# A change to a kernel

A Trainium2 kernel in Tile. Each change is traced through the code before it is run; then its result is given, and at the end why.

## The inputs

From the reference program:

~~~python
kernel_name = 'mk_conv_seq_d2_conv_nhwc64_547b87'
~~~

The reference program's inputs, by name, type and shape:

~~~text
x: float32 [8, 32, 32, 64]
L0_conv_W_curv: float32 [64, 64]
L0_conv_b_curv: float32 [64]
L0_conv_fn_gamma: float32 [64]
L0_conv_fn_beta: float32 [64]
L0_conv_W_det: float32 [64, 64]
L0_conv_b_det: float32 [64]
L0_conv_dw1: float32 [3, 3, 1, 64]
L0_conv_dw2: float32 [3, 3, 1, 64]
L0_conv_bn_gamma: float32 [64]
L0_conv_bn_beta: float32 [64]
L0_conv_W_coeff: float32 [128, 4]
L0_conv_b_coeff: float32 [4]
L0_conv_generators: float32 [4, 64, 64]
L0_conv_W_geo: float32 [384, 64]
L0_conv_b_geo: float32 [64]
L0_conv_W_hol: float32 [3, 64]
L0_conv_b_hol: float32 [64]
L0_conv_W_gate: float32 [64, 64]
L0_conv_b_gate: float32 [64]
L0_conv_layer_scale: float32 [64]
L1_conv_W_curv: float32 [64, 64]
L1_conv_b_curv: float32 [64]
L1_conv_fn_gamma: float32 [64]
L1_conv_fn_beta: float32 [64]
L1_conv_W_det: float32 [64, 64]
L1_conv_b_det: float32 [64]
L1_conv_dw1: float32 [3, 3, 1, 64]
L1_conv_dw2: float32 [3, 3, 1, 64]
L1_conv_bn_gamma: float32 [64]
L1_conv_bn_beta: float32 [64]
L1_conv_W_coeff: float32 [128, 4]
L1_conv_b_coeff: float32 [4]
L1_conv_generators: float32 [4, 64, 64]
L1_conv_W_geo: float32 [384, 64]
L1_conv_b_geo: float32 [64]
L1_conv_W_hol: float32 [3, 64]
L1_conv_b_hol: float32 [64]
L1_conv_W_gate: float32 [64, 64]
L1_conv_b_gate: float32 [64]
L1_conv_layer_scale: float32 [64]
~~~

## The kernel

This version passes the check below. Lines that stand in the diff are not repeated here, as marked.

~~~python
from contextlib import ExitStack
import concourse.bass as bass
import concourse.tile as tile
from concourse import mybir
from concourse._compat import with_exitstack
F32 = mybir.dt.float32
AF = mybir.ActivationFunctionType
ALU = mybir.AluOpType
B, HH, WW, D = 8, 32, 32, 64
S = HH * WW
NB = B // 2
CH = 512
G = 4
SHIFTS = (1, 2, 4)
EPS = 1e-6
P = 128
NW = 341
O1, O2, O3, O4 = 1, 5, 21, 85
VW = NW + 16
MT = ((0, 128), (128, 128), (256, 85))
M_GEO, M_GEOR, M_GN, M_GT, M_END = 6, 12, 15, 19, 23
NRAW = M_END * 64 + 8
B_CURV, B_DET, B_R, B_GATE, B_GEO, B_G, B_END = 0, 1, 2, 5, 6, 10, 14
(V_BCURV, V_GAMMA, V_BETA, V_BDET, V_BR, V_BNG, V_BNB, V_BGEO, V_BHOL, V_BGATE, V_LS, V_WH0) = (
    0, 1, 2, 3, 4, 7, 8, 9, 10, 11, 12, 13)
V_DW1, V_DW2, V_END = 14, 23, 32
C_ID, C_CEN, C_SEL, C_MV, C_MC, C_IDH, C_END = 0, 128, 256, 768, 770, 772, 804
K_MV, K_MC, K_IDH, K_END = 256, 258, 260, 292
# ... lines 29 to 34 stand in the diff
    dram = ctx.enter_context(tc.tile_pool(name="dram", bufs=2, space=bass.MemoryType.DRAM))
    ps = ctx.enter_context(tc.tile_pool(name="ps", bufs=5, space=bass.MemoryType.PSUM))
    acc = ctx.enter_context(tc.tile_pool(name="acc", bufs=3, space=bass.MemoryType.PSUM))
    counter = [0]
    def name(s):
        counter[0] += 1
        return f"{s}_{counter[0]}"
    def bank(s="ps"):
        return ps.tile([P, CH], F32, tag="ps", name=name(s))
    def small(s):
        return work.tile([P, CH], F32, tag="small", name=name(s), bufs=12)
# ... lines 46 to 73 stand in the diff
        return t[:, 1 + c * 16 : 17 + c * 16, 1 : WW + 1]
    def img(ap):
        return ap.rearrange("p (r w) -> p r w", w=WW)
    xr = x.rearrange("(h c p n) d -> c p h n d", h=2, c=2 * NB, p=P)
    outr = out.rearrange("(h c p n) d -> c p h (n d)", h=2, c=2 * NB, p=P)
# ... lines 79 to 99 stand in the diff
        L = Layer()
        rawt = wide(f"raw{li}")
        raw = rawt.rearrange("p g n -> p (g n)")[:, 0:NRAW]
# ... lines 103 to 123 stand in the diff
        kr = small("kr")[:, 0:192].rearrange("p (s d) -> p s d", s=3)
        tt(kk, geo[:, 1], m[:, M_GEOR : M_GEOR + 3], ALU.subtract)
# ... lines 126 to 256 stand in the diff
            )
# ... lines 258 to 270 stand in the diff
            xk = cols(q, c)
# ... lines 272 to 313 stand in the diff
        xn = [rows(XN, c) for c in range(2)]
        pd = [bank(), bank()]
        halves([(pd[c], L.bd[:, B_DET], xn[c], c, True, True) for c in range(2)])
# ... lines 317 to 393 stand in the diff
            )
        return u
    def apply(L, us, flips, more=()):
        pa = [bank(), bank()]
        for g in range(G):
            halves([(pa[c], L.bd[:, B_G + g], us[c][:, g], flips[c], g == 0, g == G - 1 and not more)
                    for c in range(2)])
        for i, pair in enumerate(more):
            halves([(pa[c], ident_on_halves, pair[c][0], pair[c][1], False, i == len(more) - 1) for c in range(2)])
        return pa
# ... lines 404 to 415 stand in the diff
            ct[:, 0:10, bs].unsqueeze(3).to_broadcast([P, 10, 4, 4]),
            ct[:, 1:11, bs].unsqueeze(2).to_broadcast([P, 10, 4, 4]),
            ALU.mult,
# ... lines 419 to 425 stand in the diff
        t2 = small("t2v")[:, 0:128].rearrange("p (j a b) -> p j a b", j=8, a=4)
        tt(
            t2,
            a1.unsqueeze(3).to_broadcast([P, 8, 4, 4]),
            b1.unsqueeze(2).to_broadcast([P, 8, 4, 4]),
            ALU.mult,
        )
        v2 = v[:, 0:8, O2:O3]
        tt(v2, a2, b2, ALU.add)
        tt(v2, v2, t2.rearrange("p j a b -> p j (a b)"), ALU.add)
        v3 = v[:, 0:8, O3:O4]
        tt(
            v3.rearrange("p j (a b) -> p j a b", a=4),
            a1.unsqueeze(3).to_broadcast([P, 8, 4, 16]),
            b2.unsqueeze(2).to_broadcast([P, 8, 4, 16]),
            ALU.mult,
        )
        t3 = small("t3v")
        tt(
            t3.rearrange("p (j a b) -> p j a b", j=8, b=4),
            a2.unsqueeze(3).to_broadcast([P, 8, 16, 4]),
            b1.unsqueeze(2).to_broadcast([P, 8, 16, 4]),
            ALU.mult,
        )
        tt(v3, v3, t3.rearrange("p (j c) -> p j c", j=8), ALU.add)
        tt(
            v[:, 0:8, O4:NW].rearrange("p j (a b) -> p j a b", a=16),
            a2.unsqueeze(3).to_broadcast([P, 8, 16, 16]),
            b2.unsqueeze(2).to_broadcast([P, 8, 16, 16]),
            ALU.mult,
# ... lines 456 to 482 stand in the diff
        for h in range(2):
# ... lines 484 to 570 stand in the diff
    for q in range(1, NB):
        load_chunk(q, 0)
        load_chunk(q, 1)
# ... lines 574 to 587 stand in the diff
    half = np.kron(np.eye(2), np.ones((64, 64)))
    c[:, C_CEN : C_CEN + 128] = np.eye(128) - half / 64
    for q in range(4):
        for h in range(2):
            for g in range(4):
                c[32 * q + 4 * h + g, C_SEL + g * 128 + h * 64 : C_SEL + g * 128 + (h + 1) * 64] = 1.0
    for h in range(2):
        c[h * 64 : (h + 1) * 64, C_MV + h] = 1.0 / 64
        c[h * 64 : (h + 1) * 64, C_MC + h] = 0.01 / 64
        for j in range(32):
            c[h * 64 + h * 32 + j, C_IDH + j] = 1.0
    return c
def _layer(np, inputs, li):
    w = {k[len(f"L{li}_conv_") :]: np.asarray(v) for k, v in inputs.items() if k.startswith(f"L{li}_conv_")}
    geo = w["W_geo"].reshape(6, 64, 64)
    mats = [w["W_curv"], w["W_det"]] + [np.roll(w["W_det"], s, axis=1) for s in SHIFTS] + [w["W_gate"]]
    mats += list(geo) + [np.roll(geo[2 * i + 1], s, axis=0) for i, s in enumerate(SHIFTS)]
    mats += list(w["generators"]) + [g.T for g in w["generators"]]
    mats += [w["W_coeff"][:64], w["W_coeff"][64:]]
    pack = np.concatenate(mats, axis=1)
    vecs = [w["b_curv"], w["fn_gamma"], w["fn_beta"], w["b_det"]] + [np.roll(w["b_det"], s) for s in SHIFTS]
    vecs += [w[n] for n in ("bn_gamma", "bn_beta", "b_geo", "b_hol", "b_gate", "layer_scale")] + [w["W_hol"][0]]
    vec = np.concatenate(
        [np.stack(vecs, axis=1), w["dw1"].reshape(9, 64).T, w["dw2"].reshape(9, 64).T], axis=1
    )
    bco = np.zeros((P, 1), np.float32)
    for q in range(4):
        for h in range(2):
            bco[32 * q + 4 * h : 32 * q + 4 * h + 4, 0] = w["b_coeff"]
    return {"pack": pack, "vec": vec, "whol": w["W_hol"].reshape(192), "bco": bco}
def kernel(**inputs):
    import numpy as _np
    import concourse.bacc as _bacc
    import concourse.tile as _tile
    from concourse import mybir as _mybir
    from concourse.bass_utils import run_bass_kernel_spmd as _run
    nc = _bacc.Bacc("TRN2", target_bir_lowering=False, num_devices=1)
    arrays = {}
    def given(name, a):
        a = _np.ascontiguousarray(a)
        arrays[name] = a
        return nc.dram_tensor(name, a.shape, _mybir.dt.from_np(a.dtype), kind="ExternalInput").ap()
    x = given("in_x", _np.asarray(inputs["x"]).reshape(B * S, D))
    consts = given("in_const", _constants(_np))
    layers = [_layer(_np, inputs, li) for li in range(2)]
    args = [[given(f"in_{n}{li}", w[n]) for li, w in enumerate(layers)] for n in ("pack", "vec", "whol", "bco")]
    out = nc.dram_tensor("out_0", (B * S, D), _mybir.dt.float32, kind="ExternalOutput").ap()
    with _tile.TileContext(nc) as tc:
        conv_seq_kernel(tc, x, consts, *args, out)
    r = _run(nc, [arrays], core_ids=[0])
    return _np.asarray(r.results[0]["out_0"]).reshape(B, HH, WW, D)
~~~

## The check

Each version is built for the chip and then run in the instruction-level simulator with its race detector on. The run must end, and the outputs must be finite and agree with the reference within bounds. A version can fail by a data race, a semaphore race, a deadlock, NaN or inf, wrong values, a read of memory that it has not written, or a refusal by the build. The simulator fills memory that was never written with NaN and refuses most reads of bytes that still belong to an earlier tile. Tile gives a tile its slot at its first write; tiles of one tag take their slots in the order in which the code first writes them, while other ready work may be reordered; a deadlock over slots is found when the kernel is built.

## Change 1, to the kernel above

~~~diff
--- before.py
+++ after.py
@@ -29,6 +29,14 @@
 @with_exitstack
 def conv_seq_kernel(ctx: ExitStack, tc: tile.TileContext, x, consts, packs, vecs, whols, bcoefs, out):
     nc = tc.nc
+    class InOrder:
+        def __init__(self, engine):
+            self.engine = engine
+        def __getattr__(self, op):
+            def issue(*args, **kwargs):
+                return tc.keep_in_program_order(getattr(self.engine, op)(*args, **kwargs))
+            return issue
+    pe, dve, act, pool, sp = (InOrder(e) for e in (nc.tensor, nc.vector, nc.scalar, nc.gpsimd, nc.sync))
     keep = ctx.enter_context(tc.tile_pool(name="keep", bufs=1))
     lay = ctx.enter_context(tc.tile_pool(name="lay", bufs=2))
     work = ctx.enter_context(tc.tile_pool(name="work", bufs=2))
@@ -46,28 +54,28 @@
     def wide(s):
         return work.tile([P, G, CH], F32, tag="wide", name=name(s), bufs=4)
     cst = keep.tile([P, K_END], F32, tag="cst", name="cst")
-    nc.sync.dma_start(cst[:, 0:256], consts[:, 0:256])
-    nc.scalar.dma_start(cst[:, 256:K_END], consts[:, C_MV:C_END])
+    sp.dma_start(cst[:, 0:256], consts[:, 0:256])
+    act.dma_start(cst[:, 256:K_END], consts[:, C_MV:C_END])
     ident = cst[:, C_ID : C_ID + 128]
     center = cst[:, C_CEN : C_CEN + 128]
     eps_t = keep.tile([P, 1], F32, tag="eps", name="eps_t")
-    nc.vector.memset(eps_t, EPS)
+    dve.memset(eps_t, EPS)
     mv = keep.tile([P, 2, 32], F32, tag="mv", name="mv")
-    nc.vector.memset(mv, 0.0)
+    dve.memset(mv, 0.0)
     sel = keep.tile([P, 4, 128], F32, tag="sel", name="sel")
-    nc.vector.memset(sel, 0.0)
+    dve.memset(sel, 0.0)
     for i in range(4):
-        nc.scalar.dma_start(sel[32 * i : 32 * i + 32, i, :], consts[32 * i : 32 * i + 32, C_SEL : C_SEL + 128])
+        act.dma_start(sel[32 * i : 32 * i + 32, i, :], consts[32 * i : 32 * i + 32, C_SEL : C_SEL + 128])
     for i in range(2):
-        nc.vector.tensor_copy(mv[:, i, 0:8:4], cst[:, K_MV + 2 * i : K_MV + 2 * i + 2])
+        dve.tensor_copy(mv[:, i, 0:8:4], cst[:, K_MV + 2 * i : K_MV + 2 * i + 2])
     X = keep.tile([P, NB * S], F32, tag="X", name="X")
     XNs = [keep.tile([P, HH + 2, WW + 2], F32, tag=f"XN{i}", name=f"XN{i}") for i in range(2)]
     Y1s = [keep.tile([P, HH + 2, WW + 2], F32, tag=f"Y{i}", name=f"Y{i}") for i in range(2)]
     for t in XNs + Y1s:
-        nc.gpsimd.memset(t[:, 0, :], 0.0)
-        nc.gpsimd.memset(t[:, HH + 1, :], 0.0)
-        nc.gpsimd.memset(t[:, 1 : HH + 1, 0], 0.0)
-        nc.gpsimd.memset(t[:, 1 : HH + 1, WW + 1], 0.0)
+        pool.memset(t[:, 0, :], 0.0)
+        pool.memset(t[:, HH + 1, :], 0.0)
+        pool.memset(t[:, 1 : HH + 1, 0], 0.0)
+        pool.memset(t[:, 1 : HH + 1, WW + 1], 0.0)
     def cols(q, c):
         return X[:, q * S + c * CH : q * S + (c + 1) * CH]
     def rows(t, c):
@@ -79,21 +87,21 @@
     def load_chunk(q, c):
         xin = work.tile([P, 4, 2, 64], F32, tag="small", name=name("xin"), bufs=12)
         for h in range(2):
-            (nc.sync, nc.scalar)[h].dma_start(xin[:, :, h, :], xr[2 * q + c, :, h])
+            (sp, act)[h].dma_start(xin[:, :, h, :], xr[2 * q + c, :, h])
         pt = bank()
         for n in range(4):
-            nc.tensor.transpose(pt[:, n * 128 : (n + 1) * 128], xin[:, n].rearrange("p h d -> p (h d)"), ident)
-        nc.vector.tensor_copy(
+            pe.transpose(pt[:, n * 128 : (n + 1) * 128], xin[:, n].rearrange("p h d -> p (h d)"), ident)
+        dve.tensor_copy(
             cols(q, c).rearrange("p (t n) -> p n t", n=4), pt.rearrange("p (n t) -> p n t", n=4)
         )
     def store_chunk(q, c):
         pt = bank()
         xv = cols(q, c).rearrange("p (t n) -> p n t", n=4)
         for n in range(4):
-            nc.tensor.transpose(pt[:, n * 128 : (n + 1) * 128], xv[:, n, :], ident)
+            pe.transpose(pt[:, n * 128 : (n + 1) * 128], xv[:, n, :], ident)
         yo = work.tile([P, 2, 256], F32, tag="small", name=name("yo"), bufs=12)
-        nc.scalar.copy(yo.rearrange("p h (n d) -> p h n d", n=4), pt.rearrange("p (n h d) -> p h n d", n=4, h=2))
-        nc.sync.dma_start(outr[2 * q + c], yo)
+        act.copy(yo.rearrange("p h (n d) -> p h n d", n=4), pt.rearrange("p (n h d) -> p h n d", n=4, h=2))
+        sp.dma_start(outr[2 * q + c], yo)
     class Layer:
         pass
     def prepare(li):
@@ -103,21 +111,21 @@
         vec = lay.tile([P, V_END], F32, tag="vec", name=f"vec{li}")
         rolled = small(f"rolled{li}")[:, 0:384].rearrange("p (s t d) -> p s t d", s=3, t=2)
         for h in range(2):
-            nc.sync.dma_start(raw[h * 64 : (h + 1) * 64, :], packs[li])
-            nc.scalar.dma_start(vec[h * 64 : (h + 1) * 64, :], vecs[li])
+            sp.dma_start(raw[h * 64 : (h + 1) * 64, :], packs[li])
+            act.dma_start(vec[h * 64 : (h + 1) * 64, :], vecs[li])
             for i, s in enumerate(SHIFTS):
                 g = packs[li][:, (M_GEO + 2 * i) * 64 : (M_GEO + 2 * i + 2) * 64].rearrange("p (t d) -> p t d", t=2)
-                nc.scalar.dma_start(rolled[h * 64 : h * 64 + 64 - s, i], g[s:64])
-                nc.scalar.dma_start(rolled[h * 64 + 64 - s : (h + 1) * 64, i], g[0:s])
+                act.dma_start(rolled[h * 64 : h * 64 + 64 - s, i], g[s:64])
+                act.dma_start(rolled[h * 64 + 64 - s : (h + 1) * 64, i], g[0:s])
         wh = lay.tile([P, 192], F32, tag="wh", name=f"wh{li}")
-        nc.scalar.dma_start(wh, whols[li].partition_broadcast(P))
+        act.dma_start(wh, whols[li].partition_broadcast(P))
         bco = lay.tile([8, 1], F32, tag="bco", name=f"bco{li}")
-        nc.scalar.dma_start(bco, bcoefs[li][0:8])
+        act.dma_start(bco, bcoefs[li][0:8])
         m = raw[:, 0 : M_END * 64].rearrange("p (m d) -> p m d", d=64)
         bd = lay.tile([P, B_END, 64], F32, tag="bd", name=f"bd{li}")
-        tt = nc.vector.tensor_tensor
-        nc.scalar.copy(bd[:, B_CURV : B_DET + 1], m[:, 0:2])
-        nc.scalar.copy(bd[:, B_GATE], m[:, 5])
+        tt = dve.tensor_tensor
+        act.copy(bd[:, B_CURV : B_DET + 1], m[:, 0:2])
+        act.copy(bd[:, B_GATE], m[:, 5])
         tt(bd[:, B_R : B_R + 3], m[:, 2:5], m[:, 1:2].to_broadcast([P, 3, 64]), ALU.add)
         geo = m[:, M_GEO : M_GEO + 6].rearrange("p (s t) d -> p t s d", t=2)
         kk = small("kk")[:, 0:192].rearrange("p (s d) -> p s d", s=3)
@@ -126,131 +134,128 @@
         tt(kk, kk, geo[:, 0], ALU.add)
         tt(kr, rolled[:, :, 1], geo[:, 1], ALU.subtract)
         tt(kr, kr, rolled[:, :, 0], ALU.add)
-        nc.vector.tensor_scalar_mul(bd[:, B_GEO : B_GEO + 3], kk, 0.5)
+        dve.tensor_scalar_mul(bd[:, B_GEO : B_GEO + 3], kk, 0.5)
         tt(kr, kr, kk, ALU.add)
         tt(kr[:, 0], kr[:, 0], kr[:, 1], ALU.add)
         tt(kr[:, 0], kr[:, 0], kr[:, 2], ALU.add)
-        nc.vector.tensor_scalar_mul(bd[:, B_GEO + 3], kr[:, 0], -0.5)
+        dve.tensor_scalar_mul(bd[:, B_GEO + 3], kr[:, 0], -0.5)
         ga = small("ga")[:, 0:256].rearrange("p (g d) -> p g d", g=G)
         tt(ga, m[:, M_GT : M_GT + G], m[:, M_GN : M_GN + G], ALU.subtract)
-        nc.vector.tensor_scalar_mul(bd[:, B_G : B_G + G], ga, 0.1)
+        dve.tensor_scalar_mul(bd[:, B_G : B_G + G], ga, 0.1)
         gw = lay.tile([P, G, 64], F32, tag="gw", name=f"gw{li}")
-        nc.vector.tensor_scalar_mul(gw, ga, -0.1)
+        dve.tensor_scalar_mul(gw, ga, -0.1)
         co = lay.tile([P, 3, 8], F32, tag="co", name=f"co{li}")
-        nc.vector.memset(co, 0.0)
+        dve.memset(co, 0.0)
         for h in range(2):
             r = slice(h * 64, (h + 1) * 64)
             for f in range(2):
                 o = 4 * (h ^ f)
-                nc.scalar.copy(co[r, f, o : o + 4], raw[r, M_END * 64 : M_END * 64 + 4])
-            nc.vector.tensor_scalar_mul(
+                act.copy(co[r, f, o : o + 4], raw[r, M_END * 64 : M_END * 64 + 4])
+            dve.tensor_scalar_mul(
                 co[r, 2, 4 * h : 4 * h + 4], raw[r, M_END * 64 + 4 : M_END * 64 + 8], 0.1
             )
         br = lay.tile([P, 3], F32, tag="br", name=f"br{li}")
         tt(br, vec[:, V_BR : V_BR + 3], vec[:, V_BDET : V_BDET + 1].to_broadcast([P, 3]), ALU.add)
         dw2 = lay.tile([P, 9], F32, tag="dw2", name=f"dw2_{li}")
-        nc.vector.tensor_scalar_mul(dw2, vec[:, V_DW2 : V_DW2 + 9], vec[:, V_BNG : V_BNG + 1])
+        dve.tensor_scalar_mul(dw2, vec[:, V_DW2 : V_DW2 + 9], vec[:, V_BNG : V_BNG + 1])
         hbc = lay.tile([P, 1], F32, tag="hbc", name=f"hbc{li}")
         tt(hbc, vec[:, V_BHOL : V_BHOL + 1], vec[:, V_BGEO : V_BGEO + 1], ALU.add)
         tt(hbc, hbc, vec[:, V_WH0 : V_WH0 + 1], ALU.add)
-        nc.vector.tensor_scalar_mul(wh, wh, 1.0 / (S * D))
+        dve.tensor_scalar_mul(wh, wh, 1.0 / (S * D))
         wh4 = lay.tile([P, 64], F32, tag="wh4", name=f"wh4_{li}")
-        nc.vector.tensor_scalar_mul(wh4, wh[:, 64:128], 0.5)
+        dve.tensor_scalar_mul(wh4, wh[:, 64:128], 0.5)
         L.vec, L.wh, L.wh4, L.bco, L.bd, L.co, L.gw, L.dw2, L.hbc, L.br = vec, wh, wh4, bco, bd, co, gw, dw2, hbc, br
         return L
     def v1(L, i):
         return L.vec[:, i : i + 1]
     def halves(specs):
-        first = True
         for h in range(2):
             for o, wt, mov, flip, start, stop in specs:
                 r = slice(h * 64, (h + 1) * 64)
                 t = (h ^ flip) * 64
-                ins = nc.tensor.matmul(o[t : t + 64], wt[r], mov[r], start=start, stop=stop)
-                if not first:
-                    tc.keep_in_program_order(ins)
-                first = False
-    def words(L):
+                pe.matmul(o[t : t + 64], wt[r], mov[r], start=start, stop=stop)
+    def evacuate(dst, src):
+        counter[0] += 1
+        if counter[0] % 2:
+            act.copy(dst, src)
+        else:
+            dve.tensor_copy(dst, src)
+    def pairs_of_letters(L):
         gw, bd = L.gw, L.bd
-        w2 = wide("w2").rearrange("p g n -> p (g n)")[:, 0:1024].rearrange("p (w d) -> p w d", d=64)
+        w2 = lay.tile([P, 16, 64], F32, tag="w2", name=name("w2"), bufs=1)
         for a0 in (0, 2):
             p2 = bank()
             for a in (a0, a0 + 1):
                 halves([(p2[:, (a - a0) * 256 : (a - a0 + 1) * 256], bd[:, B_G + a], gw.rearrange("p g d -> p (g d)"),
                          0, True, True)])
-            nc.vector.tensor_copy(w2[:, a0 * 4 : a0 * 4 + 8, :].rearrange("p w d -> p (w d)"), p2)
-            yield
-        pq = [acc.tile([P, CH], F32, tag="acc", name=name("pq")) for _ in MT]
-        evacuated = [0]
-        def evacuate(dst, src):
-            evacuated[0] += 1
-            if evacuated[0] % 2:
-                nc.scalar.copy(dst, src)
+            dve.tensor_copy(w2[:, a0 * 4 : a0 * 4 + 8, :].rearrange("p w d -> p (w d)"), p2)
+        L.w2 = w2
+        L.gram = lay.tile([P, 3, NW], F32, tag="gram", name=name("gram"), bufs=1)
+    def gram(L, quarter):
+        gw, bd, w2 = L.gw, L.bd, L.w2
+        W = work.tile([P, 8, NW], F32, tag="v", name=name("W"))
+        def js(jh):
+            j0 = jh * 32 + quarter * 8
+            return slice(j0, j0 + 8)
+        pool.tensor_copy(W[:, :, 0], cst[:, K_IDH + quarter * 8 : K_IDH + quarter * 8 + 8])
+        for jh in range(2):
+            r = slice(jh * 64, (jh + 1) * 64)
+            pool.tensor_copy(W[r, :, O1:O2], gw[r, :, js(jh)].rearrange("p g j -> p j g"))
+        def product(dst, lefts, right):
+            n = right.shape[1]
+            half = len(lefts) // 2
+            pws = [bank(), bank()]
+            for i in range(half):
+                for rt in range(2):
+                    left = lefts[rt * half + i]
+                    r = slice(rt * 64, (rt + 1) * 64)
+                    for jh in range(2):
+                        pe.matmul(
+                            pws[rt][jh * 64 : (jh + 1) * 64, i * n * 8 : (i + 1) * n * 8],
+                            left[r],
+                            right[r, :, js(jh)],
+                            start=True,
+                            stop=True,
+                        )
+            nw = n * half
+            for rt in range(2):
+                evacuate(
+                    W[:, :, dst + rt * nw : dst + (rt + 1) * nw],
+                    pws[rt][:, 0 : nw * 8].rearrange("p (w j) -> p j w", j=8),
+                )
+        letters = [bd[:, B_G + a] for a in range(G)]
+        product(O2, letters, gw)
+        product(O3, letters, w2)
+        for ab in range(0, 16, 8):
+            lefts = [w2[:, (i % 4) * 4 + i // 4, :] for i in range(ab, ab + 8)]
+            product(O4 + 16 * ab, lefts, w2)
+        for mi, (m0, mn) in enumerate(MT):
+            pq = acc.tile([P, CH], F32, tag="acc", name=name("pq"))
+            for j in range(8):
+                pe.matmul(pq[0:mn, m0:NW], W[:, j, m0 : m0 + mn], W[:, j, m0:NW], start=(j == 0), stop=(j == 7))
+            to = L.gram[0:mn, mi, m0:NW]
+            if quarter == 0:
+                dve.tensor_copy(to, pq[0:mn, m0:NW])
             else:
-                nc.vector.tensor_copy(dst, src)
-        for quarter in range(4):
-            W = work.tile([P, 8, NW], F32, tag="v", name=name("W"))
-            def js(jh):
-                j0 = jh * 32 + quarter * 8
-                return slice(j0, j0 + 8)
-            nc.gpsimd.tensor_copy(W[:, :, 0], cst[:, K_IDH + quarter * 8 : K_IDH + quarter * 8 + 8])
-            for jh in range(2):
-                r = slice(jh * 64, (jh + 1) * 64)
-                nc.gpsimd.tensor_copy(W[r, :, O1:O2], gw[r, :, js(jh)].rearrange("p g j -> p j g"))
-            def product(dst, lefts, right):
-                n = right.shape[1]
-                half = len(lefts) // 2
-                pws = [bank(), bank()]
-                for i in range(half):
-                    for rt in range(2):
-                        left = lefts[rt * half + i]
-                        r = slice(rt * 64, (rt + 1) * 64)
-                        for jh in range(2):
-                            nc.tensor.matmul(
-                                pws[rt][jh * 64 : (jh + 1) * 64, i * n * 8 : (i + 1) * n * 8],
-                                left[r],
-                                right[r, :, js(jh)],
-                                start=True,
-                                stop=True,
-                            )
-                nw = n * half
-                for rt in range(2):
-                    evacuate(
-                        W[:, :, dst + rt * nw : dst + (rt + 1) * nw],
-                        pws[rt][:, 0 : nw * 8].rearrange("p (w j) -> p j w", j=8),
-                    )
-            letters = [bd[:, B_G + a] for a in range(G)]
-            product(O2, letters, gw)
-            product(O3, letters, w2)
-            yield
-            for ab in range(0, 16, 8):
-                lefts = [w2[:, (i % 4) * 4 + i // 4, :] for i in range(ab, ab + 8)]
-                product(O4 + 16 * ab, lefts, w2)
-                yield
-            for mi, (m0, mn) in enumerate(MT):
-                for j in range(8):
-                    nc.tensor.matmul(
-                        pq[mi][0:mn, m0:NW],
-                        W[:, j, m0 : m0 + mn],
-                        W[:, j, m0:NW],
-                        start=(quarter == 0 and j == 0),
-                        stop=(quarter == 3 and j == 7),
-                    )
-            yield
+                dve.tensor_add(to, to, pq[0:mn, m0:NW])
+    def traces_of_words(L):
+        gram = L.gram
+        pm = [None, bank(), bank()]
         for mi, mj in ((0, 1), (0, 2), (1, 2)):
             (m0, mn), (n0, nn) = MT[mi], MT[mj]
-            t = small("mirror")
-            evacuate(t[0:mn, 0:nn], pq[mi][0:mn, n0 : n0 + nn])
-            nc.tensor.transpose(pq[mj][0:nn, m0 : m0 + mn], t[0:mn, 0:nn], ident[0:mn, 0:mn])
+            pe.transpose(pm[mj][0:nn, m0 : m0 + mn], gram[0:mn, mi, n0 : n0 + nn], ident[0:mn, 0:mn])
+        for mi in (1, 2):
+            m0, mn = MT[mi]
+            act.copy(gram[0:mn, mi, 0:m0], pm[mi][0:mn, 0:m0])
         T8 = lay.tile([P, 3, NW], F32, tag="T8", name=name("T8"))
         for mi, (m0, mn) in enumerate(MT):
-            q, t = pq[mi][0:mn], T8[0:mn, mi]
-            nc.vector.tensor_copy(t[:, 0:1], q[:, 0:1])
-            nc.vector.tensor_scalar_mul(t[:, O1:O2], q[:, O1:O2], -1.0)
-            nc.vector.tensor_copy(
+            q, t = gram[0:mn, mi], T8[0:mn, mi]
+            dve.tensor_copy(t[:, 0:1], q[:, 0:1])
+            dve.tensor_scalar_mul(t[:, O1:O2], q[:, O1:O2], -1.0)
+            dve.tensor_copy(
                 t[:, O2:O3].rearrange("p (a b) -> p a b", a=4), q[:, O2:O3].rearrange("p (b a) -> p a b", a=4)
             )
-            nc.vector.tensor_scalar_mul(
+            dve.tensor_scalar_mul(
                 t[:, O3:O4].rearrange("p (a b c) -> p a b c", a=4, b=4),
                 q[:, O3:O4].rearrange("p (c b a) -> p a b c", a=4, b=4),
                 -1.0,
@@ -258,13 +263,13 @@
             tv = t[:, O4:NW].rearrange("p (a b c d) -> p a b c d", a=4, b=4, c=4)
             qv = q[:, O4:NW].rearrange("p (d c b a) -> p a b c d", a=4, b=4, c=4)
             for a in range(4):
-                nc.scalar.copy(tv[:, a], qv[:, a])
+                act.copy(tv[:, a], qv[:, a])
         L.T8 = T8
-        yield
     class Unit:
         pass
     def normalise(U):
         L, q, XN = U.L, U.q, U.XN
+        U.xf = exchanged(cols(q, 1), "xf")
         st = bank("st")
         U.cv = []
         for c in range(2):
@@ -272,42 +277,47 @@
             pc = bank()
             halves([(pc, L.bd[:, B_CURV], xk, 0, True, True)])
             cv = small("cv")
-            nc.scalar.activation(cv, pc, AF.Tanh, bias=v1(L, V_BCURV))
+            act.activation(cv, pc, AF.Tanh, bias=v1(L, V_BCURV))
             U.cv.append(cv)
             px = bank()
-            nc.tensor.matmul(px, center, xk, start=True, stop=True)
+            pe.matmul(px, center, xk, start=True, stop=True)
             sq = small("sq")
-            nc.scalar.activation(sq, px, AF.Square)
-            nc.scalar.copy(rows(XN, c), img(px))
+            act.activation(sq, px, AF.Square)
+            act.copy(rows(XN, c), img(px))
             t2 = small("t2")
-            nc.gpsimd.tensor_mul(t2, cv, cv)
+            pool.tensor_mul(t2, cv, cv)
             for i in range(4):
                 n = slice(i * 128, (i + 1) * 128)
-                nc.tensor.matmul(
+                pe.matmul(
                     st[32 * i : 32 * i + 32, c * 128 : (c + 1) * 128], mv[:, 0], sq[:, n], start=True, stop=True
                 )
             for i in range(4):
                 n = slice(i * 128, (i + 1) * 128)
-                nc.tensor.matmul(
+                pe.matmul(
                     st[32 * i : 32 * i + 32, 256 + c * 128 : 256 + (c + 1) * 128], mv[:, 1], t2[:, n],
                     start=True, stop=True,
                 )
-            yield
+            yield 1.8, None
         dev = small("dev")
-        nc.scalar.activation(dev, st, AF.Sqrt, bias=eps_t)
+        act.activation(dev, st, AF.Sqrt, bias=eps_t)
         rden = work.tile([P, 256], F32, tag="rden", name=name("rden"), bufs=2)
-        nc.vector.scalar_tensor_tensor(rden, dev[:, 256:512], 1.0, dev[:, 0:256], ALU.add, ALU.mult)
-        nc.vector.reciprocal(rden, rden)
+        dve.scalar_tensor_tensor(rden, dev[:, 256:512], 1.0, dev[:, 0:256], ALU.add, ALU.mult)
+        dve.reciprocal(rden, rden)
         for c in range(2):
             pr = bank()
             for i in range(4):
-                nc.tensor.matmul(
+                pe.matmul(
                     pr[:, i * 128 : (i + 1) * 128], sel[:, i], rden[:, c * 128 : (c + 1) * 128], start=True, stop=True
                 )
             xn = rows(XN, c)
-            nc.vector.tensor_mul(xn, xn, img(pr))
-            nc.scalar.activation(xn, xn, AF.Identity, bias=v1(L, V_BETA), scale=v1(L, V_GAMMA))
-        yield
+            dve.tensor_mul(xn, xn, img(pr))
+            act.activation(xn, xn, AF.Identity, bias=v1(L, V_BETA), scale=v1(L, V_GAMMA))
+        yield 1.8, None
+    def coefficients(U, c, f):
+        cb = work.tile([P, G, CH], F32, tag="cb", name=name("cb"), bufs=4)
+        for h in range(2):
+            sp.dma_start(cb[h * 64 : (h + 1) * 64], U.cd[h ^ f, :, c * CH : (c + 1) * CH].partition_broadcast(64))
+        return cb
     def features(U):
         L, q, XN = U.L, U.q, U.XN
         C8 = work.tile([8, S + 8], F32, tag="C8", name=name("C8"), bufs=1)
@@ -317,77 +327,71 @@
         sq = []
         for c in range(2):
             det = small("det")
-            nc.scalar.activation(det, pd[c], AF.Identity, bias=v1(L, V_BDET))
+            act.activation(det, pd[c], AF.Identity, bias=v1(L, V_BDET))
             sq.append(wide("sq"))
-            nc.scalar.activation(sq[c][:, 3], pd[c], AF.Square, bias=v1(L, V_BDET))
+            act.activation(sq[c][:, 3], pd[c], AF.Square, bias=v1(L, V_BDET))
             p8 = bank()
             o8 = p8[0:8, :]
-            nc.tensor.matmul(o8, L.co[:, c], det, start=True, stop=False)
-            nc.tensor.matmul(o8, L.co[:, 2], U.cv[c], start=False, stop=True)
-            nc.scalar.activation(C8[:, c * CH : (c + 1) * CH], o8, AF.Tanh, bias=L.bco)
-        yield
-        nc.vector.tensor_copy(C8[:, S : S + 8], C8[:, 0:8])
+            pe.matmul(o8, L.co[:, c], det, start=True, stop=False)
+            pe.matmul(o8, L.co[:, 2], U.cv[c], start=False, stop=True)
+            act.activation(C8[:, c * CH : (c + 1) * CH], o8, AF.Tanh, bias=L.bco)
+        yield 0.3, None
+        dve.tensor_copy(C8[:, S : S + 8], C8[:, 0:8])
         cd = dram.tile([2, G, S], F32, tag="cd", name=name("cd"), bufs=4)
-        nc.sync.dma_start(cd.rearrange("h g s -> (h g) s"), C8[:, 0:S])
-        U.cb = []
-        for c, f in ((0, 0), (1, 1), (1, 0)):
-            cb = work.tile([P, G, CH], F32, tag="cb", name=name("cb"), bufs=4)
-            for h in range(2):
-                nc.sync.dma_start(
-                    cb[h * 64 : (h + 1) * 64], cd[h ^ f, :, c * CH : (c + 1) * CH].partition_broadcast(64)
-                )
-            U.cb.append(cb)
+        sp.dma_start(cd.rearrange("h g s -> (h g) s"), C8[:, 0:S])
+        U.cd = cd
+        U.cb = [coefficients(U, 0, 0), coefficients(U, 1, 1)]
         pt = bank()
         for j in range(11):
-            nc.tensor.transpose(pt[:, j * 8 : j * 8 + 8], C8[:, j : j + 1017 : 8], ident[0:8, 0:8])
+            pe.transpose(pt[:, j * 8 : j * 8 + 8], C8[:, j : j + 1017 : 8], ident[0:8, 0:8])
         ct = work.tile([P, 11, 8], F32, tag="ct", name=name("ct"), bufs=2)
-        nc.vector.tensor_copy(ct.rearrange("p j c -> p (j c)"), pt[:, 0:88])
+        dve.tensor_copy(ct.rearrange("p j c -> p (j c)"), pt[:, 0:88])
         u1 = work.tile([P, 10, 8], F32, tag="u1", name=name("u1"), bufs=2)
-        nc.vector.tensor_add(u1, ct[:, 0:10], ct[:, 1:11])
+        dve.tensor_add(u1, ct[:, 0:10], ct[:, 1:11])
         U.ct, U.u1 = ct, u1
-        yield
+        yield 0.4, (U.n, "coefficients")
         for i in range(3):
             pr = [bank(), bank()]
             halves([(pr[c], L.bd[:, B_R + i], xn[c], c, True, True) for c in range(2)])
             for c in range(2):
-                nc.scalar.activation(sq[c][:, i], pr[c], AF.Square, bias=L.br[:, i : i + 1])
-            yield
+                act.activation(sq[c][:, i], pr[c], AF.Square, bias=L.br[:, i : i + 1])
+            yield 0.3, None
         pg = [bank(), bank()]
         for i in range(4):
             halves([(pg[c], L.bd[:, B_GEO + i], sq[c][:, i], c, i == 0, i == 3) for c in range(2)])
         U.geo = []
         for c in range(2):
             geo = work.tile([P, CH], F32, tag="GEO", name=name("GEO"), bufs=4)
-            nc.scalar.copy(geo, pg[c])
+            act.copy(geo, pg[c])
             U.geo.append(geo)
         U.geo[1] = exchanged(U.geo[1], "geof")
-        yield
+        yield 0.3, None
     def convolve(U):
         L, XN, Y1 = U.L, U.XN, U.Y1
         def tap(t, i):
             return t[:, i // 3 : i // 3 + HH, i % 3 : i % 3 + WW]
         xi, yi = XN[:, 1 : HH + 1, 1 : WW + 1], Y1[:, 1 : HH + 1, 1 : WW + 1]
-        nc.vector.tensor_scalar_mul(yi, tap(XN, 0), v1(L, V_DW1))
-        yield
+        dve.tensor_scalar_mul(yi, tap(XN, 0), v1(L, V_DW1))
+        yield 1.28, None
         for i in range(1, 9):
-            nc.vector.scalar_tensor_tensor(yi, tap(XN, i), v1(L, V_DW1 + i), yi, ALU.mult, ALU.add)
-            yield
-        nc.scalar.activation(xi, xi, AF.Identity, bias=v1(L, V_BNB), scale=-1.0)
+            dve.scalar_tensor_tensor(yi, tap(XN, i), v1(L, V_DW1 + i), yi, ALU.mult, ALU.add)
+            yield 1.28, None
+        act.activation(xi, xi, AF.Identity, bias=v1(L, V_BNB), scale=-1.0)
         for i in range(9):
-            nc.vector.scalar_tensor_tensor(xi, tap(Y1, i), L.dw2[:, i : i + 1], xi, ALU.mult, ALU.add)
-            yield
+            dve.scalar_tensor_tensor(xi, tap(Y1, i), L.dw2[:, i : i + 1], xi, ALU.mult, ALU.add)
+            yield 1.28, (U.n, "ctx") if i == 8 else None
     def exchanged(src, s):
         t = small(s)
         d = t if len(src.shape) == 2 else img(t)
         for h in range(2):
-            nc.sync.dma_start(d[h * 64 : (h + 1) * 64], src[(1 - h) * 64 : (2 - h) * 64])
+            sp.dma_start(d[h * 64 : (h + 1) * 64], src[(1 - h) * 64 : (2 - h) * 64])
         return t
     def spread(cb, xk):
         u = wide("u")
         if len(xk.shape) == 2:
-            nc.vector.tensor_mul(u, cb, xk.unsqueeze(1).to_broadcast([P, G, CH]))
+            dve.tensor_mul(u, cb, xk.unsqueeze(1).to_broadcast([P, G, CH]))
         else:
-            nc.vector.tensor_mul(
+            dve.tensor_mul(
                 u.rearrange("p g (r w) -> p g r w", w=WW),
                 cb.rearrange("p g (r w) -> p g r w", w=WW),
                 xk.unsqueeze(1).to_broadcast([P, G, CH // WW, WW]),
@@ -404,12 +408,12 @@
     idh = keep.tile([P, 64], F32, tag="idh", name="idh")
     for h in range(2):
         r = slice(h * 64, (h + 1) * 64)
-        nc.vector.tensor_copy(idh[r], ident[r, r])
+        dve.tensor_copy(idh[r], ident[r, r])
     ident_on_halves = idh
     def word_coefficients(U, b):
         ct, u1 = U.ct, U.u1
         bs = slice(4 * b, 4 * b + 4)
-        tt = nc.vector.tensor_tensor
+        tt = dve.tensor_tensor
         u2 = work.tile([P, 10, 4, 4], F32, tag="u2", name=name("u2"))
         tt(
             u2,
@@ -419,7 +423,7 @@
         )
         u2f = u2.rearrange("p j a b -> p j (a b)")
         v = work.tile([P, 8, NW], F32, tag="v", name=name("v"))
-        nc.gpsimd.memset(v[:, 0:8, 0:1], 1.0)
+        pool.memset(v[:, 0:8, 0:1], 1.0)
         a1, b1 = u1[:, 0:8, bs], u1[:, 2:10, bs]
         a2, b2 = u2f[:, 0:8], u2f[:, 2:10]
         tt(v[:, 0:8, O1:O2], a1, b1, ALU.add)
@@ -456,27 +460,32 @@
         )
         pv = work.tile([P, 4, VW], F32, tag="pv", name=name("pv"))
         for a, z, a_from in ((0, 112, 1), (112, P - 1, 113), (P - 1, P, 0)):
-            nc.sync.dma_start(pv[a:z, :, 0:NW], v[a_from : a_from + z - a, 0:4])
+            sp.dma_start(pv[a:z, :, 0:NW], v[a_from : a_from + z - a, 0:4])
         tt(pv[:, :, NW:VW], a2[:, 0:4], a2[:, 4:8], ALU.add)
-        tt(pv[:, :, 0:NW], pv[:, :, 0:NW], v[:, 0:4], ALU.add)
         return v, pv
-    def correlate(U, b, v, pv, mi):
+    def add_partners(vp):
+        v, pv = vp
+        dve.tensor_tensor(pv[:, :, 0:NW], pv[:, :, 0:NW], v[:, 0:4], ALU.add)
+    def correlate(U, v, pv, mi):
         m0, mn = MT[mi]
         n = VW if mi == 0 else NW
         pc = acc.tile([P, CH], F32, tag="acc", name=name("pc"))
         for j in range(4):
-            nc.tensor.matmul(pc[0:mn, 0:n], v[:, 4 + j, m0 : m0 + mn], pv[:, j, 0:n], start=(j == 0), stop=(j == 3))
+            pe.matmul(pc[0:mn, 0:n], v[:, 4 + j, m0 : m0 + mn], pv[:, j, 0:n], start=(j == 0), stop=(j == 3))
+        return pc
+    def contract(U, b, mi, pc):
+        mn = MT[mi][1]
         T8, R, R2, RC = U.L.T8, U.R, U.R2, U.RC
         dump = small("dump")
-        nc.vector.scalar_tensor_tensor(
+        dve.scalar_tensor_tensor(
             dump[0:mn, 0:NW], pc[0:mn, 0:NW], 1.0, T8[0:mn, mi], ALU.mult, ALU.mult, accum_out=R[0:mn, mi, b : b + 1]
         )
         if mi == 0:
-            nc.vector.scalar_tensor_tensor(
+            dve.scalar_tensor_tensor(
                 dump[0:1, NW:VW], pc[0:1, NW:VW], 1.0, T8[0:1, 0, O2:O3], ALU.mult, ALU.mult,
                 accum_out=R2[0:1, b : b + 1],
             )
-        nc.vector.tensor_mul(RC[0:mn, mi, b : b + 1], pc[0:mn, 0:1], T8[0:mn, mi, 0:1])
+        dve.tensor_mul(RC[0:mn, mi, b : b + 1], pc[0:mn, 0:1], T8[0:mn, mi, 0:1])
     def hol_bias(U):
         L, R, R2, RC = U.L, U.R, U.R2, U.RC
         ph = bank()
@@ -484,87 +493,83 @@
             o = ph[h * 64 : (h + 1) * 64, 0:1]
             bs = slice(h, h + 1)
             for mi, (m0, mn) in enumerate(MT):
-                nc.tensor.matmul(o, L.wh[0:mn, 128:192], R[0:mn, mi, bs], start=(mi == 0), stop=False)
-                nc.tensor.matmul(o, L.wh4[0:mn], RC[0:mn, mi, bs], start=False, stop=False)
-            nc.tensor.matmul(o, L.wh4[0:1], R[0:1, 0, bs], start=False, stop=False)
-            nc.tensor.matmul(o, L.wh[0:1, 0:64], R2[0:1, bs], start=False, stop=True)
+                pe.matmul(o, L.wh[0:mn, 128:192], R[0:mn, mi, bs], start=(mi == 0), stop=False)
+                pe.matmul(o, L.wh4[0:mn], RC[0:mn, mi, bs], start=False, stop=False)
+            pe.matmul(o, L.wh4[0:1], R[0:1, 0, bs], start=False, stop=False)
+            pe.matmul(o, L.wh[0:1, 0:64], R2[0:1, bs], start=False, stop=True)
         hb = work.tile([P, 1], F32, tag="hb", name=name("hb"))
-        nc.vector.tensor_scalar(hb, ph[:, 0:1], L.hbc, None, ALU.add)
+        dve.tensor_scalar(hb, ph[:, 0:1], L.hbc, None, ALU.add)
         return hb
-    def advance(U):
+    def advance(U, fill, until):
         L, q, XN = U.L, U.q, U.XN
         U.R = work.tile([P, 3, 2], F32, tag="R", name=name("R"))
         U.R2 = work.tile([1, 2], F32, tag="R2", name=name("R2"))
         U.RC = work.tile([P, 3, 2], F32, tag="RC", name=name("RC"))
-        cba, cbf, cbn = U.cb
+        until((U.n, "coefficients"))
+        cba, cbf = U.cb
+        cbn = coefficients(U, 1, 0)
         xs = [cols(q, c) for c in range(2)]
-        xf = exchanged(xs[1], "xf")
-        pa = apply(L, [spread(cba, xs[0]), spread(cbf, xf)], (0, 1))
-        yield
-        v0 = word_coefficients(U, 0)
-        yield
+        pa = apply(L, [spread(cba, xs[0]), spread(cbf, U.xf)], (0, 1))
+        v1_ = word_coefficients(U, 1)
+        fill(0.5)
         y1 = [small("y1"), small("y1")]
         us = []
         for c, cb in enumerate((cba, cbn)):
             us.append(spread(cb, pa[c]))
-            nc.scalar.mul(y1[c], pa[c], 300.0)
+            act.mul(y1[c], pa[c], 300.0)
         y1[1] = exchanged(y1[1], "y1f")
         pa = apply(L, us, (0, 1))
-        yield
-        v1_ = word_coefficients(U, 1)
+        pcs = [correlate(U, *U.v0, mi) for mi in range(3)]
+        fill(3.5)
         for mi in range(3):
-            correlate(U, 0, *v0, mi)
-        yield
+            contract(U, 0, mi, pcs[mi])
+        add_partners(v1_)
         y2 = [small("y2"), small("y2")]
         us = []
         for c, cb in enumerate((cba, cbf)):
             us.append(spread(cb, pa[c]))
-            nc.scalar.mul(y2[c], pa[c], -30.0)
+            act.mul(y2[c], pa[c], -30.0)
         pa = apply(L, us, (0, 1), more=([(y2[0], 0), (y2[1], 1)], [(y1[0], 0), (y1[1], 1)]))
-        yield
-        for mi in range(3):
-            correlate(U, 1, *v1_, mi)
+        pcs = [correlate(U, *v1_, mi) for mi in range(3)]
+        until((U.n, "ctx"))
         cx = [rows(XN, c) for c in range(2)]
         cf = exchanged(cx[1], "cf")
-        yield
+        fill(4)
+        for mi in range(3):
+            contract(U, 1, mi, pcs[mi])
+        if U.n < 4:
+            if U.n == 0:
+                pairs_of_letters(Ls[1])
+            gram(Ls[1], U.n)
+            if U.n == 3:
+                traces_of_words(Ls[1])
         for c in range(2):
-            nc.vector.scalar_tensor_tensor(xs[c], pa[c], -0.001, xs[c], ALU.mult, ALU.add)
+            dve.scalar_tensor_tensor(xs[c], pa[c], -0.001, xs[c], ALU.mult, ALU.add)
+        us = [spread(cba, cx[0]), spread(cbf, cf)]
         hb = hol_bias(U)
-        yield
-        us = [spread(cba, cx[0]), spread(cbf, cf)]
         pa = apply(L, us, (0, 1), more=([(cx[0], 0), (cf, 1)], [(U.geo[0], 0), (U.geo[1], 1)]))
-        yield
+        fill(4)
+        gates = []
         for c in range(2):
             stream = small("stream")
-            nc.scalar.activation(stream, pa[c], AF.Identity, bias=hb)
+            act.activation(stream, pa[c], AF.Identity, bias=hb)
             pg = bank()
             halves([(pg, L.bd[:, B_GATE], stream, 0, True, True)])
             gate = small("gate")
-            nc.scalar.activation(gate, pg, AF.Sigmoid, bias=v1(L, V_BGATE))
-            nc.vector.scalar_tensor_tensor(gate, gate, v1(L, V_LS), stream, ALU.mult, ALU.mult)
-            nc.gpsimd.tensor_add(xs[c], xs[c], gate)
-            yield
+            act.activation(gate, pg, AF.Sigmoid, bias=v1(L, V_BGATE))
+            gates.append((gate, stream))
+        until((U.n + 1, "first v"))
+        for c, (gate, stream) in enumerate(gates):
+            dve.scalar_tensor_tensor(gate, gate, v1(L, V_LS), stream, ALU.mult, ALU.mult)
+            pool.tensor_add(xs[c], xs[c], gate)
         if U.last:
             for c in range(2):
                 store_chunk(q, c)
-        yield
-    def weave(main, side, ratio):
-        for _ in main:
-            for _ in range(ratio):
-                if next(side, 0) == 0:
-                    pass
-        for _ in side:
-            pass
-    def chain(*gs):
-        for g in gs:
-            yield from g
     units = []
     for n in range(2 * NB):
         U = Unit()
         U.n, U.q, U.last, U.XN, U.Y1 = n, n % NB, n >= NB, XNs[n % 2], Y1s[n % 2]
         units.append(U)
-    def begin(U):
-        return chain(normalise(U), features(U), convolve(U))
     load_chunk(0, 0)
     load_chunk(0, 1)
     Ls = [prepare(0)]
@@ -574,14 +579,35 @@
     Ls.append(prepare(1))
     for U in units:
         U.L = Ls[U.n // NB]
-    weave(begin(units[0]), words(Ls[0]), 1)
-    for n, U in enumerate(units):
-        sides = []
-        if n + 1 < len(units):
-            sides.append(begin(units[n + 1]))
-        if n == 1:
-            sides.append(words(Ls[1]))
-        weave(advance(U), chain(*sides), 3)
+    def others():
+        for n, U in enumerate(units):
+            yield from normalise(U)
+            yield from features(U)
+            if n == 0:
+                pairs_of_letters(Ls[0])
+                for quarter in range(4):
+                    gram(Ls[0], quarter)
+                    yield 4.0, None
+                traces_of_words(Ls[0])
+            yield from convolve(U)
+            U.v0 = word_coefficients(U, 0)
+            yield 5.7, None
+            add_partners(U.v0)
+            yield 1.5, (n, "first v")
+    side = others()
+    done = set()
+    def fill(us):
+        while us > 0:
+            t, what = next(side, (1000.0, None))
+            us -= t
+            done.add(what)
+    def until(what):
+        while what not in done and what[0] < len(units):
+            t, w_ = next(side)
+            done.add(w_)
+    for U in units:
+        until((U.n, "first v"))
+        advance(U, fill, until)
 def _constants(np):
     c = np.zeros((P, C_END), np.float32)
     c[:, C_ID : C_ID + 128] = np.eye(128)
~~~

### Trace

1. Hunks in order.
- `InOrder` wraps the five engines, so every instruction passes through `tc.keep_in_program_order`. The calls in setup, load, store and `prepare` are renamed.
- `halves` drops its `first` flag.
- `words` becomes `pairs_of_letters`, `gram` and `traces_of_words`. New tiles `w2` and `gram` go into `lay` with `bufs=1`, and `pq` is now per quarter in `acc`.
- `normalise` makes `U.xf` early (`small`). `coefficients` fills `cb`, the third one now in `advance`. `add_partners` is split off, and `correlate` is split into `correlate` and `contract` (`acc`).
- `advance` becomes a plain function calling `fill` and `until`. The driver is one generator, `others`.

2. Space. The growth is `w2` (16·64·4 = 4096 bytes) plus `gram` (3·341·4 = 4092, padded to 4096).
- `keep`: 1168+32+256+2048+16384+9248+9248+256 = 38640.
- `lay` at two buffers: 2·(128+768+32+3584+1024+96+32+64+32+256+4096) = 20224, plus the new 8192.
- `work`: small 24576, wide 32768, rden 2048, C8 4128, cb 32768, ct 704, u1 640, GEO 8192, u2 1280, v 21824, pv 2·5728 = 11456, and four tiny tags 256, giving 140640.
- Total: 207696. The Trainium skill's SBUF page leaves about 208 KiB usable on trn2. It fits with about 5 KiB spare. PSUM is 5+3 = 8 banks.

3. Side schedule. When `advance(n)` starts, the generator stands just after `(n, "first v")`.
- `fill(0.5)` takes one step of 1.8: `normalise(n+1)`, chunk 0.
- `fill(3.5)` takes 1.8 and 1.8, ending at −0.1: `normalise` is complete.
- The next `fill(4)` takes 0.3+0.4+0.9+0.3 = 1.9 (all of `features`) plus two taps of 1.28.
- The last `fill(4)` takes four taps. `until((n+1, "first v"))` runs the rest.

For n = 7 the side runs dry: `next(side, (1000.0, None))` ends a fill, and `what[0] < len(units)` is 8 < 8, so `until` returns. No StopIteration arises.

4. Can strict order deadlock over slots? If each engine keeps program order, the whole program order is a feasible execution provided that, at each first write, the live tiles of the tag fit. Each tag is therefore counted along that order.

5. `ps`, 5 slots.
- After the first `apply`, `pa` holds 2. Chunk 0 of `normalise` adds `st`, `pc` and `px`: 5. `pc` and `px` are read at once by `act`, and only `st` stays.
- The second `pa`: both spreads and both `act.mul` calls have read the old pair before it is written, so `st` + 2. Chunk 1 again reaches 5. `dev` then frees `st`, and `pr` follows.
- In `features`, `pa` 2 + `pd` 2 + `p8` = 5. The second `p8` comes after the first one's Tanh and after `pd[0]` is read.
- In `advance`, `gram` has `pa` 2 + `pws` 2, the next product's banks following the evacuations. `pm` 2 + `pa` 2 = 4.

The bound is met but not passed.

6. `acc`, 3 slots. `pcs` of block 0 holds 3 across `fill(3.5)`, and that fill writes no `acc` tile. `contract(U, 0, ...)` precedes the next `correlate`, and `contract(U, 1, ...)` precedes `gram`. Startup calls to `gram` precede any `pc`.

7. `small`, 12 slots. The peak is near the `y2` stage: `geof`(n), `xf`(n+1), `cv` 2, `y1[0]`, `y1f`, `y2` 2, `y2f` = 9. In `fill(3.5)` the live set is `geof`, `xf`, `cv` 2, `y1[0]`, `y1f`, plus `sq` and `t2`: 8. At the gates: `xf`, `geof`(n+1), `stream` 2, `gate` 2, plus `t2v` and `t3v`: 8.

8. `cb`, 4 slots, looks tight: `cba`, `cbf`, `cbn` of n plus two of n+1 make five. `cbn` is last read in the second spread, before `fill(4)` runs `features(n+1)`, so the fifth finds that slot free. Would a slot rotation be fatal? `cbf`(n+1) would then wait on `spread(cba, cx[0])`, a `dve` instruction. What is queued behind it on `sp` before that spread is only the `geof` exchange for unit n+1, which the spread does not read, and `cf` was issued earlier. But the fifth takes the free slot, so this wait does not arise and there is no cycle.

9. `wide`, 4 slots: `us` 2 at a time, each consumed by its `apply` before a fill, and `sq` 2, consumed within one `fill(4)`. `v`, 2 slots: `v0` and `v1_`. Both are correlated before `gram` writes `W` and before `word_coefficients(n+1, 0)`, which only the last `until` reaches. `pv` follows the same pattern. `w2` and `gram` with one buffer: layer 1's first write is in `advance(0)`, after `traces_of_words(Ls[0])` has been issued.

10. Values of the Gram matrix. Each quarter runs its own group over j = 0..7 in its own bank, `start=(j == 0)`. Quarter 0 is copied and later ones are added by `dve.tensor_add(to, to, pq...)`, which has one PSUM operand. `W` is written completely: column 0, 1:5, 5:21 (nw 8 twice), 21:85 (32 twice), 85:213 and 213:341. Lower blocks: `pm[1]` columns 0:128 and `pm[2]` columns 0:128 and 128:256 are transposed, and `gram[0:mn, mi, 0:m0]` copies exactly 128 and 256. Two transposes share bank `pm[2]`. The PSUM page says a cleared zero region loses bits, not data, so the first block survives. `T8` of layer 1 is set at n = 3, before unit 4's `contract`.

11. Moved reads. `add_partners(U.v0)` runs before `"first v"`, and `add_partners(v1_)` runs before its `correlate`. `U.xf` is read from `cols(q, 1)` in `normalise(n+1)`; the last writer of that column range is unit n−3, already issued. `normalise(n+2)` writes `XN` of the same parity only from `advance(n+1)`, after unit n's reads. `U.ct` and `U.u1` are read by `word_coefficients(U, 1)` before `features(n+1)`, with two slots. `cd` has four buffers, and `cbn` reads `U.cd` at the head of its own `advance`. The `"ctx"` tag always precedes `"first v"`, so that `until` adds nothing.

12. Engine legality. `pool` touches only SBUF (`W`, `t2`, `v`, `xs`, borders). Row and column halves keep the same tile positions. `keep_in_program_order` now receives results of DMA, copy and activation calls; the printed lines show it used only on a matmul before. Its acceptance of a DMA rests on the builder, but nothing printed speaks against it.

13. Weighing. No read lacks a preceding writer, and no tag exceeds its slots in program order. The riskiest new point is `ps` at exactly five in `features`, closed by `act.activation(sq[c][:, 3], pd[c], ...)` and the Tanh preceding the next `p8`. SBUF fits with about 5 KiB. The expected outcome is a pass, with leftover risk in the builder's handling of forced order.

Verdict before the run: it passes the check (chance of passing: 80 in 100).

### Result

The version passed the check.

## Why change 1 passed

A near version deadlocked:

~~~text
DeadlockException: Deadlock detected!
Tile pq_244_1458 (needed by I-1592, InstMatmult from kernel.py::37) is waiting for a slot of tag 'acc' of pool 'acc' (bufs=3); all of that tag's slots are held by pc_265_1574, pc_266_1579, pc_267_1584.
Tile W_287_1769 (needed by I-1770, InstTensorCopy from kernel.py::37) is waiting for a slot of tag 'v' of pool 'work' (bufs=2); all of that tag's slots are held by W_247_1461, W_269_1616.
If the tiles on a line above must be live at the same time, raise bufs= for their tag or give some of them another tag.
  line 655, in kernel: with _tile.TileContext(nc) as tc:
~~~

From that version to this one (the hunks that bear on the fault; 3 others are left out):

~~~diff
--- before.py
+++ after.py
@@ -184,70 +190,65 @@
                          0, True, True)])
             dve.tensor_copy(w2[:, a0 * 4 : a0 * 4 + 8, :].rearrange("p w d -> p (w d)"), p2)
-            yield
-        pq = [acc.tile([P, CH], F32, tag="acc", name=name("pq")) for _ in MT]
-        evacuated = [0]
-        def evacuate(dst, src):
-            evacuated[0] += 1
-            if evacuated[0] % 2:
-                act.copy(dst, src)
+        L.w2 = w2
+        L.gram = lay.tile([P, 3, NW], F32, tag="gram", name=name("gram"), bufs=1)
+    def gram(L, quarter):
+        gw, bd, w2 = L.gw, L.bd, L.w2
+        W = work.tile([P, 8, NW], F32, tag="v", name=name("W"))
+        def js(jh):
+            j0 = jh * 32 + quarter * 8
+            return slice(j0, j0 + 8)
+        pool.tensor_copy(W[:, :, 0], cst[:, K_IDH + quarter * 8 : K_IDH + quarter * 8 + 8])
+        for jh in range(2):
+            r = slice(jh * 64, (jh + 1) * 64)
+            pool.tensor_copy(W[r, :, O1:O2], gw[r, :, js(jh)].rearrange("p g j -> p j g"))
+        def product(dst, lefts, right):
+            n = right.shape[1]
+            half = len(lefts) // 2
+            pws = [bank(), bank()]
+            for i in range(half):
+                for rt in range(2):
+                    left = lefts[rt * half + i]
+                    r = slice(rt * 64, (rt + 1) * 64)
+                    for jh in range(2):
+                        pe.matmul(
+                            pws[rt][jh * 64 : (jh + 1) * 64, i * n * 8 : (i + 1) * n * 8],
+                            left[r],
+                            right[r, :, js(jh)],
+                            start=True,
+                            stop=True,
+                        )
+            nw = n * half
+            for rt in range(2):
+                evacuate(
+                    W[:, :, dst + rt * nw : dst + (rt + 1) * nw],
+                    pws[rt][:, 0 : nw * 8].rearrange("p (w j) -> p j w", j=8),
+                )
+        letters = [bd[:, B_G + a] for a in range(G)]
+        product(O2, letters, gw)
+        product(O3, letters, w2)
+        for ab in range(0, 16, 8):
+            lefts = [w2[:, (i % 4) * 4 + i // 4, :] for i in range(ab, ab + 8)]
+            product(O4 + 16 * ab, lefts, w2)
+        for mi, (m0, mn) in enumerate(MT):
+            pq = acc.tile([P, CH], F32, tag="acc", name=name("pq"))
+            for j in range(8):
+                pe.matmul(pq[0:mn, m0:NW], W[:, j, m0 : m0 + mn], W[:, j, m0:NW], start=(j == 0), stop=(j == 7))
+            to = L.gram[0:mn, mi, m0:NW]
+            if quarter == 0:
+                dve.tensor_copy(to, pq[0:mn, m0:NW])
             else:
-                dve.tensor_copy(dst, src)
-        for quarter in range(4):
-            W = work.tile([P, 8, NW], F32, tag="v", name=name("W"))
-            def js(jh):
-                j0 = jh * 32 + quarter * 8
-                return slice(j0, j0 + 8)
-            pool.tensor_copy(W[:, :, 0], cst[:, K_IDH + quarter * 8 : K_IDH + quarter * 8 + 8])
-            for jh in range(2):
-                r = slice(jh * 64, (jh + 1) * 64)
-                pool.tensor_copy(W[r, :, O1:O2], gw[r, :, js(jh)].rearrange("p g j -> p j g"))
-            def product(dst, lefts, right):
-                n = right.shape[1]
-                half = len(lefts) // 2
-                pws = [bank(), bank()]
-                for i in range(half):
-                    for rt in range(2):
-                        left = lefts[rt * half + i]
-                        r = slice(rt * 64, (rt + 1) * 64)
-                        for jh in range(2):
-                            pe.matmul(
-                                pws[rt][jh * 64 : (jh + 1) * 64, i * n * 8 : (i + 1) * n * 8],
-                                left[r],
-                                right[r, :, js(jh)],
-                                start=True,
-                                stop=True,
-                            )
-                nw = n * half
-                for rt in range(2):
-                    evacuate(
-                        W[:, :, dst + rt * nw : dst + (rt + 1) * nw],
-                        pws[rt][:, 0 : nw * 8].rearrange("p (w j) -> p j w", j=8),
-                    )
-            letters = [bd[:, B_G + a] for a in range(G)]
-            product(O2, letters, gw)
-            product(O3, letters, w2)
-            yield
-            for ab in range(0, 16, 8):
-                lefts = [w2[:, (i % 4) * 4 + i // 4, :] for i in range(ab, ab + 8)]
-                product(O4 + 16 * ab, lefts, w2)
-                yield
-            for mi, (m0, mn) in enumerate(MT):
-                for j in range(8):
-                    pe.matmul(
-                        pq[mi][0:mn, m0:NW],
-                        W[:, j, m0 : m0 + mn],
-                        W[:, j, m0:NW],
-                        start=(quarter == 0 and j == 0),
-                        stop=(quarter == 3 and j == 7),
-                    )
-            yield
+                dve.tensor_add(to, to, pq[0:mn, m0:NW])
+    def traces_of_words(L):
+        gram = L.gram
+        pm = [None, bank(), bank()]
         for mi, mj in ((0, 1), (0, 2), (1, 2)):
             (m0, mn), (n0, nn) = MT[mi], MT[mj]
-            t = small("mirror")
-            evacuate(t[0:mn, 0:nn], pq[mi][0:mn, n0 : n0 + nn])
-            pe.transpose(pq[mj][0:nn, m0 : m0 + mn], t[0:mn, 0:nn], ident[0:mn, 0:mn])
+            pe.transpose(pm[mj][0:nn, m0 : m0 + mn], gram[0:mn, mi, n0 : n0 + nn], ident[0:mn, 0:mn])
+        for mi in (1, 2):
+            m0, mn = MT[mi]
+            act.copy(gram[0:mn, mi, 0:m0], pm[mi][0:mn, 0:m0])
         T8 = lay.tile([P, 3, NW], F32, tag="T8", name=name("T8"))
         for mi, (m0, mn) in enumerate(MT):
-            q, t = pq[mi][0:mn], T8[0:mn, mi]
+            q, t = gram[0:mn, mi], T8[0:mn, mi]
             dve.tensor_copy(t[:, 0:1], q[:, 0:1])
             dve.tensor_scalar_mul(t[:, O1:O2], q[:, O1:O2], -1.0)
@@ -538,4 +538,10 @@
         for mi in range(3):
             contract(U, 1, mi, pcs[mi])
+        if U.n < 4:
+            if U.n == 0:
+                pairs_of_letters(Ls[1])
+            gram(Ls[1], U.n)
+            if U.n == 3:
+                traces_of_words(Ls[1])
         for c in range(2):
             dve.scalar_tensor_tensor(xs[c], pa[c], -0.001, xs[c], ALU.mult, ALU.add)
@@ -586,7 +595,4 @@
             add_partners(U.v0)
             yield 1.5, (n, "first v")
-            if n == 1:
-                for step in words(Ls[1]):
-                    yield 1.0, None
     side = others()
     done = set()
~~~

With `InOrder`, each engine issues in program order, so it is enough that the slots suffice in that order. The tag that the near version overran is `acc`, three slots. `advance` fills all three with `pcs` and calls `fill` before `contract` reads them.

Two things keep this safe. `fill(3.5)` and the next `fill(4)` reach only `normalise`, `features` and two convolution taps, none of which writes `acc`. And `gram(Ls[1], U.n)` stands after `contract(U, 1, mi, pcs[mi])`, contains no `yield`, and reads each `pq` before moving on.

The near version took three `pq` at once and ran `words(Ls[1])` as side steps inside the fills. Its message has `pq_244_1458` waiting at I-1592 while `pc_265_1574`, `pc_266_1579` and `pc_267_1584` hold `acc`. By the code those are likely the block 1 `pcs`. Their `contract` sits on `dve` behind evacuations in the same fill, whose products sit on `pe` behind I-1592: a cycle. The message's second line, `W_287_1769` waiting on `W_247_1461` and `W_269_1616`, is likely its consequence, since `W_247` is freed only by matmuls into `pq`.

The rule, program order plus a slot taken at first write, comes from the code and the stated check; the message confirms it.

On a chip. No chip run of this version is shown, and a pass in the simulator leaves that open.

The trace in hindsight. Step 6 decided it, resting on step 3's fill counts, which recount correctly; it names one ordering that the near version lacked, `contract(U, 1, ...)` before `gram`. It passes over the other: block 1's `pcs` are held across `fill(4)`, the fill in which the near version first wrote `pq`; by step 3's counts that fill now runs only `features` and two taps.

Step 7 is false twice. "y2 2, y2f = 9": `y2` is never exchanged, only `y1[1]` is, so the list is 8. "plus `t2v` and `t3v`: 8": the last read of `t2v` precedes the first write of `t3v`, so that list gives 7. Twelve slots hold either way.

Step 5 overcounts in the same way. In `normalise` the Tanh reads `pc` before `px` is first written, and in `features` both reads of `pd[0]` precede the first `p8`, so each place reaches at most 4 banks, not 5. Step 13's "exactly five in `features`" falls with it; five slots hold.

Step 11's "the last writer of that column range is unit n−3" holds only from n = 3; for n = 0 to 2 it is `load_chunk`, also issued earlier.

Step 2's terms add up to 207696 bytes, but `cst` (1168) and the four `XN` and `Y` tiles (4624 each) are not rounded up to a multiple of 32 bytes as its other terms are; with those 80 bytes the total is 207776, which leaves about 5,000 spare. Step 12 left the builder's acceptance of `keep_in_program_order` on DMAs to a guess; the pass settles that, and that the space fits.

To carry over. When engines are held to program order and side work is interleaved by a generator, check for each `fill` which pool tags the caller holds unread across it and whether any step that fill can reach first-writes the same tag.
